# Macaron layer: soft mixture-of-experts feed-forwards around gated attention with decay

A Trainium2 kernel in raw Bass, and a series of changes to it. Each change is traced through the code, then its result is given.

Each feed-forward runs a routing, an expert and a combine stage, and each engine follows its own instruction stream, ordered against the others by semaphore counts. In the combine stage the sync engine loads stored logits into two alternating `lt` buffers, the vector engine adds the negated row maxima that the tensor engine spreads into `ps_r`, and the scalar engine takes exponentials chunk by chunk. These values are split into a float32r high part and a low part: the scalar engine writes the high parts, the vector and pool engines subtract to get the low parts, and the tensor engine sums the products in one PSUM bank per token tile. The expert outputs are split in the same way into the two halves of `eo`, one half per batch parity. The vector engine then normalises each tile, adds the input `x_in`, and the sync engine stores the result.

## The inputs

The reference program's inputs, by name, type and shape:

~~~text
L0_attn_x: float32 [4, 2048, 256]
L0_attn_W_q: float32 [256, 256]
L0_attn_W_k: float32 [256, 256]
L0_attn_W_v: float32 [256, 256]
L0_attn_W_g: float32 [256, 256]
L0_attn_W_o: float32 [256, 256]
L0_attn_log_decay: float32 [256]
L0_ffn_norm_g: float32 [256]
L0_ffn_norm_b: float32 [256]
L0_ffn_slot_g: float32 [256]
L0_ffn_slot_b: float32 [256]
L0_ffn_scale: float32 [1]
L0_ffn_slot_embeds: float32 [16, 64, 256]
L0_ffn_Wg: float32 [16, 256, 512]
L0_ffn_bg: float32 [16, 512]
L0_ffn_Wu: float32 [16, 256, 512]
L0_ffn_bu: float32 [16, 512]
L0_ffn_Wd: float32 [16, 512, 256]
L0_ffn_bd: float32 [16, 256]
~~~

## The kernel

This version passes the check below. Parts that the changes do not touch are left out, as marked.

~~~python
from contextlib import ExitStack
import concourse.bass as bass
from concourse import mybir
F32 = mybir.dt.float32
F32R = mybir.dt.float32r
ALU = mybir.AluOpType
ACT = mybir.ActivationFunctionType
AX_X = mybir.AxisListType.X
P = 128
B, T, D = 4, 2048, 256
E, S, F = 16, 64, 512
CHUNK = 32
EPS = 1e-5
KD = D // P
KF = F // P
SL = E * S
NSC = SL // P
GT = 4
GN = GT * P
NG = T // GN
BANK = 512
HB = SL // BANK
DMA = 16
class Scope:
# ... lines 25 to 27 left out
    def sb(self, name, shape, dt=F32):
        return self.ctx.enter_context(self.nc.sbuf_tensor(self.tag + name, shape, dt))
    def ps(self, name, shape):
        return self.ctx.enter_context(self.nc.psum_tensor(self.tag + name, shape, F32))
    def sem(self, name):
        self.sems.append(self.nc.alloc_semaphore(self.tag + name))
        return self.sems[-1]
# ... lines 35 to 38 left out
def rd(ap):
    return ap.bitcast(F32)
# ... lines 41 to 46 left out
def setup_stage(nc, c, prm):
    with ExitStack() as ctx:
# ... lines 49 to 62 left out
        LOADS = 8 + 2 * KD
# ... lines 64 to 66 left out
        def _(sp):
            sp.dma_start(emb[:, :, :], prm["slot_embeds"].rearrange("e s d -> (e s) d")
                         .rearrange("(t p) d -> p t d", p=P)).then_inc(loads, DMA)
            sp.dma_start(slot_g[:, :], row(prm["slot_g"])).then_inc(loads, DMA)
            sp.dma_start(slot_b[:, :], row(prm["slot_b"])).then_inc(loads, DMA)
            sp.dma_start(scale[:, :], row(prm["scale"])).then_inc(loads, DMA)
            sp.dma_start(norm_g[:, :], row(prm["norm_g"])).then_inc(loads, DMA)
            sp.dma_start(norm_b[:, :], row(prm["norm_b"])).then_inc(loads, DMA)
            for name, v in (("gain", "norm_g"), ("shift", "norm_b")):
                for k in range(KD):
                    sp.dma_start(c[name][:, k:k + 1], prm[v][k * P:(k + 1) * P].rearrange("(p a) -> p a", a=1))\
                      .then_inc(loads, DMA)
            for i, name in enumerate(("bg", "bu")):
                sp.dma_start(bias_rows[:, i, :], prm[name].rearrange("e (c p) -> (e c) p", p=P)).then_inc(loads, DMA)
            sp.wait_ge(loads, LOADS * DMA)
        @block.gpsimd
        def _(pool):
            pool.memset(c["ones"][:, :], 1.0).then_inc(const_done, 1)
            pool.memset(c["minus_half"][:, :], -0.5).then_inc(const_done, 1)
            pool.memset(c["ident"][:, :], 0.0).then_inc(ident_zero, 1)
            pool.wait_ge(ident_zero, 1)
            pool.affine_select(out=c["ident"][:, :], in_=c["ident"][:, :], compare_op=ALU.not_equal, fill=1.0,
                               base=0, pattern=[[-1, P]], channel_multiplier=1).then_inc(const_done, 1)
            pool.wait_ge(mv_done, NSC)
            pool.tensor_scalar(var_eps[:, :], mv[:, :, 1], 1.0, EPS, ALU.mult, ALU.add).then_inc(var_done, 1)
            pool.wait_ge(var_done, 1)
            pool.wait_ge(const_done, 3)
            pool.tensor_tensor(rstd[:, :], var_eps[:, :], c["minus_half"][:, 0:NSC], ALU.pow).then_inc(rstd_done, 1)
# ... lines 95 to 145 left out
        def _(act):
            for n in range(KD * HB):
                k, h = n // HB, n % HB
                act.wait_ge(tr_done, n + 1)
                act.activation(c["emb_hi"][:, k, h * BANK:(h + 1) * BANK], tr[n % 2][:, :], ACT.Copy).then_inc(hi_done, 1)
            act.wait_ge(bias_tr, 1)
            act.activation(c["biases"][:, :], tr[0][:, 0:2 * E * KF], ACT.Copy).then_inc(bias_done, 1)
def route_stage(nc, c, tag, x_in, slots, neg_row_max, logits_dram, xn_dram):
    with ExitStack() as ctx:
# ... lines 155 to 189 left out
        LAST = B * NG - 1
        HALF = NSC // 2
        def batches(eng, emit):
            emit(0, True, False)
            with eng.Fori(1, B - 1) as b:
                emit(b, True, True)
            emit(B - 1, True, True)
            emit(B, False, True)
        def exp_of(g, fill):
            return et if fill else lt[:, g, :, :]
        def exists(b, g, ahead):
            return not isinstance(b, int) or b * NG + g + ahead <= LAST
        @block.sync
# ... lines 203 to 260 left out
            def emit(b, fill, drain):
                for g in range(NG):
                    i = b * NG + g
                    if fill and exists(b, g, 2):
                        norm_scale(i + 2, g % 2)
                        normalize(i + 2, g % 2)
            batches(pool, emit)
        @block.vector
        def _(dve):
# ... lines 270 to 299 left out
            def negative_max(b, i, j, h, drain):
                dve.wait_ge(slot_max, HALF * i + 2 * (h + 1))
                if drain:
                    dve.wait_ge(exp_done, NSC * (j + 1))
                half = slice(h * HALF, (h + 1) * HALF)
                dve.tensor_reduce(neg_max[:, half], gmax[:, half, :], AX_X, ALU.max, negate=True).then_inc(max_done, 1)
# ... lines 306 to 331 left out
            def emit(b, fill, drain):
                for g in range(NG):
# ... lines 334 to 364 left out
                    if drain and g == NG - 1:
                        dve.wait_ge(exp_done, NSC * (j + 1))
                        dve.tensor_reduce(tsum[:, :], gsum[:, :, :], AX_X, ALU.add).then_inc(tsum_done, 1)
                        dve.wait_ge(tsum_done, 1 + b)
                        dve.reciprocal(inv[:, :], tsum[:, :]).then_inc(inv_done, 1)
                        dve.wait_ge(inv_done, b)
                        dve.wait_ge(inv_mm, 1 + HB * (b - 1))
                        dve.tensor_tensor(diag[:, :, :], c["ident"][:, :].unsqueeze(1).to_broadcast([P, NSC, P]),
# ... lines 373 to 395 left out
        def _(act):
            def transposed_hi(i, par, k):
                act.wait_ge(xT_tr, KD * i + k + 1)
                act.activation(xT_hi[par][:, k, :], ps_t[k][:, :], ACT.Copy).then_inc(xT_hi_done, 1)
            def logits_out(b, g, i, sc, drain):
                act.wait_ge(logit_mm, NSC * i + sc + 1)
                if drain:
                    act.wait_ge(exp_done, NSC * (i - NG) + sc + 1)
                    act.wait_ge(lt_stored[g], DMA * b)
                act.activation(lt[:, g, sc, :], ps_l[sc % 2][:, :], ACT.Identity,
                               bias=c["slot_shift"][:, sc:sc + 1]).then_inc(logit_out, 1)
            def exponentials(g, fill, chunks):
                for sc in chunks:
                    act.activation(exp_of(g, fill)[:, sc, :], lt[:, g, sc, :], ACT.Exp, bias=neg_max[:, sc:sc + 1],
                                   accum_out=gsum[:, sc, g:g + 1]).then_inc(exp_done, 1)
            act.sem_inc(inv_out, 1)
            for k in range(KD):
                transposed_hi(0, 0, k)
            def emit(b, fill, drain):
                for g in range(NG):
# ... lines 416 to 424 left out
                    if fill:
                        logits_out(b, g, i, 0, drain)
                        if late:
                            logits_out(b, g, i, 1, drain)
                    if fill and exists(b, g, 1):
                        for k in range(KD):
                            transposed_hi(i + 1, (g + 1) % 2, k)
                    if fill:
                        if not late:
                            logits_out(b, g, i, 1, drain)
                        for sc in range(2, NSC) if not drain else (2,):
                            logits_out(b, g, i, sc, drain)
                    if drain:
                        for t in range(GT):
                            if t == 0:
                                act.wait_ge(xback_loaded[g % 2], DMA * (j // 2 + 1))
                            act.wait_ge(dispatched, 1 + GT * j + max(t - 1, 0))
                            act.activation(xs_hi[t % 2][:, :], xback[g % 2][:, t, :], ACT.Copy).then_inc(xs_hi_done, 1)
                            for h in range(HB):
                                act.wait_ge(e_tr, 1 + HB * (GT * j + t) + h + 1)
                                act.activation(e_hi[t % 2][:, h * BANK:(h + 1) * BANK], ps_t[h][:, :],
                                               ACT.Copy).then_inc(e_hi_done, 1)
                            if fill:
                                for sc in ((3, 4), (5,), (6,), (7,) if g == NG - 1 else ())[t]:
# ... lines 449 to 453 left out
                        if g == NG - 1:
                            act.wait_ge(scaled, 1 + KD * HB * (b - 1))
                            for h in range(HB):
                                act.wait_ge(inv_mm, 1 + HB * (b - 1) + h + 1)
                                act.activation(inv_rows[:, h * BANK:(h + 1) * BANK], ps_t[h][:, :],
                                               ACT.Copy).then_inc(inv_out, 1)
                    if fill and g == NG - 1:
                        act.wait_ge(tsum_done, 1 + b)
                        act.wait_ge(e_tr, 1 + HB * GT * b * NG)
                        more = exists(b, g, 1)
                        if not more:
                            act.wait_ge(lt_stored[0], DMA * B)
# ... lines 466 to 468 left out
                    if drain and g == NG - 1:
                        for k in range(KD):
                            for h in range(HB):
                                act.wait_ge(scaled, 1 + KD * HB * (b - 1) + HB * k + h + 1)
                                half = slots[:, k, h * (E // HB):(h + 1) * (E // HB), b - 1, :]
                                act.activation(half, half, ACT.Identity, bias=c["shift"][:, k:k + 1],
                                               scale=c["gain"][:, k:k + 1]).then_inc(slots_done, 1)
            batches(act, emit)
        @block.tensor
        def _(pe):
# ... lines 479 to 526 left out
            for s in (dispatched, inv_mm, e_tr, row_tr):
                pe.sem_inc(s, 1)
            transpose_tokens(0, 0)
            def emit(b, fill, drain):
                for g in range(NG):
                    i = b * NG + g
                    j = i - NG
                    begin = isinstance(b, int) and b == 0 and g == 0
                    mm = (lambda sc: logits(i, g % 2, sc, begin)) if fill else (lambda sc: None)
                    nxt = fill and exists(b, g, 1)
                    late = fill and not drain and g > 0
                    mm(0)
                    if late:
                        transpose_row_max(i - 1)
                        mm(1)
                    if nxt:
                        pe.wait_ge(xT_lo_done, KD * (i + 1))
                        if not begin:
                            pe.wait_ge(row_max_done, i)
                        if drain:
                            pe.wait_ge(e_lo_done, 1 + HB * GT * j)
                            if g == 0:
                                pe.wait_ge(inv_out, 1 + HB * (b - 1))
                        transpose_tokens(i + 1, (g + 1) % 2)
                    if not late:
                        mm(1)
                    mm(2)
                    if drain and (fill or g == 0):
                        pe.wait_ge(exp_done, NSC * (j + 1))
                        if nxt:
                            pe.wait_ge(xT_lo_done, KD * (i + 2))
                        else:
                            pe.wait_ge(row_max_done, min(i, LAST + 1))
                            pe.wait_ge(e_lo_done, 1 + HB * GT * j)
                            if g == 0:
# ... lines 562 to 565 left out
                    for t in range(GT):
                        if drain:
                            pe.wait_ge(e_lo_done, 1 + HB * (GT * j + t + 1))
                            if t < GT - 1:
                                transpose_exp(j, g, t + 1, fill)
                            elif g == NG - 1:
                                pe.wait_ge(diag_done, b)
                                for h in range(HB):
                                    pe.matmul(ps_t[h][:, :], c["ones"][:, :],
                                              diag[:, h * (BANK // P):(h + 1) * (BANK // P), :],
                                              start=True, stop=True).then_inc(inv_mm, 1)
                            elif not fill:
                                pe.wait_ge(exp_done, NSC * (j + 2))
                                transpose_exp(j + 1, g + 1, 0, False)
                            dispatch(b, g, j, t)
                        if t < NSC - 5:
                            mm(5 + t)
                    if fill and (drain or g == NG - 1):
                        if nxt:
                            pe.wait_ge(xT_lo_done, KD * (i + 2))
                        if drain and g == NG - 1:
                            pe.wait_ge(inv_out, 1 + HB * b)
                        transpose_row_max(i)
            batches(pe, emit)
def expert_stage(nc, c, tag, prm, slots, eout, neg_row_max, max_rows_dram):
    with ExitStack() as ctx:
        al = Scope(nc, ctx, tag)
# ... lines 593 to 599 left out
        R = B * S
# ... lines 601 to 632 left out
            def emit(pair, first):
                for q in range(2):
                    e = 2 * pair + q
                    if not first:
                        sp.wait_ge(gate_lo, e - 1)
                        sp.wait_ge(up_lo, e - 1)
                        sp.wait_ge(down_lo, e - 1)
                    for n in "gu":
                        sp.dma_start(raw[n][q][:, :, :], w_src[n][e]).then_inc(gate_up_loaded[q], DMA)
                    sp.dma_start(raw["d"][q][:, :, :], w_src["d"][e]).then_inc(down_loaded[q], DMA)
                    if not first:
                        load_bias(e - 2, q, isinstance(pair, int) and pair == 1)
# ... lines 645 to 654 left out
        def _(pool):
            def emit(pair, first):
                for q in range(2):
                    e = 2 * pair + q
                    pool.wait_ge(gate_up_hi, 2 * (e + 1))
                    pool.tensor_tensor(lo["u"][q][:, :, :], raw["u"][q][:, :, :], rd(hi["u"][q][:, :, :]),
                                       ALU.subtract).then_inc(up_lo, 1)
                    if not first:
                        pool.wait_ge(down_mm, e - 1)
                    pool_wait(pool, c, down_loaded[q], DMA * (pair + 1))
                    pool.tensor_scalar(hi["d"][q][:, :, :], raw["d"][q][:, :, :], 1.0, 0.0, ALU.mult, ALU.add).then_inc(down_hi, 1)
                    pool.wait_ge(down_hi, e + 1)
                    pool.tensor_tensor(lo["d"][q][:, :, :], raw["d"][q][:, :, :], rd(hi["d"][q][:, :, :]),
                                       ALU.subtract).then_inc(down_lo, 1)
            pairs(pool, emit)
        @block.scalar
        def _(act):
            def weights_hi(e, pair, q, first):
# ... lines 673 to 675 left out
                for n in "gu":
                    act.activation(hi[n][q][:, :, :], raw[n][q][:, :, :], ACT.Copy).then_inc(gate_up_hi, 1)
                act.activation(in_hi[q][:, :, :].rearrange("p k (b s) -> p k b s", s=S), slots[:, :, e, :, :],
                               ACT.Copy).then_inc(in_hi_done, 1)
            nrm = neg_row_max[:, :, :, :].rearrange("p b g t -> p (b g t)")
            act.activation(max_parts[:, 0, :], nrm, ACT.Copy).then_inc(max_hi_done, 1)
            weights_hi(0, 0, 0, True)
            act.wait_ge(max_tr, 1)
            act.activation(max_rows[:, :], ps_m[:, 0:P], ACT.Copy).then_inc(max_out, 1)
            def emit(pair, first, last):
                for q in range(2):
# ... lines 687 to 696 left out
                    if not first:
                        act.wait_ge(down_mm, e - 1)
                    act.activation(h_hi[q][:, :, :], gel[q][:, :, :], ACT.Copy).then_inc(h_hi_done, 1)
            emit(0, True, False)
            with act.Fori(1, E // 2 - 1) as pair:
# ... lines 702 to 704 left out
        def _(dve):
# ... lines 706 to 714 left out
            def rows_out(e, pair, q):
                dve.wait_ge(down_mm, e + 1)
                dve.wait_ge(bd_loaded[q], DMA * (pair + 1))
                for b in range(B):
                    half = slice((b % 2) * S, (b % 2) * S + S)
                    dve.tensor_tensor(eout[q * S:(q + 1) * S, b, pair, :], ps_o[q][half, (b // 2) * D:(b // 2 + 1) * D],
                                      bd[q][half, :], ALU.add).then_inc(eout_done, 1)
            dve.sem_inc(eout_done, 1)
            dve.wait_ge(max_hi_done, 1)
            dve.tensor_tensor(max_parts[:, 1, :], neg_row_max[:, :, :, :].rearrange("p b g t -> p (b g t)"),
                              rd(max_parts[:, 0, :]), ALU.subtract).then_inc(max_lo_done, 1)
            parts_lo(0, 0)
            def emit(pair, first, last):
                for q in range(2):
                    e = 2 * pair + q
                    if not (last and q == 1):
                        parts_lo(e + 1, 1 - q)
                    for f in range(KF):
                        dve.wait_ge(gelu_done, KF * e + f + 1)
                        dve.scalar_tensor_tensor(out=gel[q][:, f, :], in0=ps_h[f][:, R:2 * R],
                                                 scalar=c["biases"][:, bass.ds(E * KF + e * KF + f, 1)],
                                                 in1=gel[q][:, f, :], op0=ALU.add, op1=ALU.mult).then_inc(hidden_out, 1)
                    dve.wait_ge(h_hi_done, e + 1)
                    dve.tensor_tensor(h_lo[q][:, :, :], gel[q][:, :, :], rd(h_hi[q][:, :, :]), ALU.subtract).then_inc(h_lo_done, 1)
                    if not (first and q == 0):
                        rows_out(e - 1, pair - 1 + q, 1 - q)
# ... lines 741 to 781 left out
                hidden(2 * pair, 0, False)
                down(2 * pair - 1, 1, False)
                hidden(2 * pair + 1, 1, False)
                down(2 * pair, 0, False)
            down(E - 1, 1, False)
def combine_stage(nc, c, tag, x_in, x_out, logits_dram, max_rows_dram, eout):
    NT = T // P
    W = 2 * D + 2
    LO = D + 2
    BY_POOL = (0, 2, 4, 6)
    BY_DVE = tuple(sc for sc in range(NSC) if sc not in BY_POOL)
    TAIL = 4
    AHEAD = 8
    LO_AHEAD = 4
    BEGIN = {0: [(t, 0) for t in range(GT - 1)],
             1: [(t, 1) for t in range(GT - 1)] + [(GT - 1, 0), (GT - 1, 1)]}
    with ExitStack() as ctx:
        al = Scope(nc, ctx, tag)
        lt = [al.sb(f"lt{i}", [P, NSC, GN]) for i in range(2)]
        e_hi, e_lo = al.sb("e_hi", [P, NSC, GN], F32R), al.sb("e_lo", [P, NSC, GN], F32R)
        xin = [al.sb(f"xin{i}", [P, GT, D]) for i in range(2)]
        xout = [al.sb(f"xout{i}", [P, GT, D]) for i in range(2)]
        eo = al.sb("eo", [P, 2, NSC, W], F32R)
        max_rows = [al.sb(f"max_rows{i}", [P, GN], F32R) for i in range(2)]
        ones = al.sb("ones", [P, P], F32R)
        half_inv = [al.sb(f"half_inv{t}", [P, 1]) for t in range(GT)]
        ps_r = [al.ps(f"ps_r{i}", [P, BANK]) for i in range(2)]
        ps_e = [al.ps(f"ps_e{i}", [P, BANK]) for i in range(2)]
        ps_y = [al.ps(f"ps_y{t}", [P, BANK]) for t in range(GT)]
        lt_loaded = [[al.sem(f"lt_loaded{i}{h}") for h in range(2)] for i in range(2)]
        rows_loaded = [al.sem(f"rows_loaded{i}") for i in range(2)]
        x_loaded = [al.sem(f"x_loaded{i}") for i in range(2)]
        stored = [al.sem(f"stored{i}") for i in range(2)]
        names = ("zeroed", "max_mm", "shifted", "exp_done", "hi_done", "lo_by_dve", "lo_by_pool",
                 "inv_done", "chunk_used", "mixed", "finished", "twos_done", "eo_hi_first", "eo_hi_done", "eo_lo_first",
                 "eo_lo_done", "half_read")
        (zeroed, max_mm, shifted, exp_done, hi_done, lo_by_dve, lo_by_pool,
         inv_done, chunk_used, mixed, finished, twos_done, eo_hi_first, eo_hi_done, eo_lo_first,
         eo_lo_done, half_read) = (al.sem(n) for n in names)
        block = ctx.enter_context(nc.Block())
        LAST = B * NG - 1
        def batches(eng, emit):
            emit(0)
            with eng.Fori(1, B - 1) as b:
                emit(b)
            emit(B - 1)
        def exists(b, g, ahead):
            return not isinstance(b, int) or b * NG + g + ahead <= LAST
        def known(b, g):
            return b * NG + g if isinstance(b, int) else B * NG
        @block.sync
        def _(sp):
            x_g = x_in.rearrange("b (g p t) d -> (b g) p t d", g=NG, t=GT)
            y_g = x_out.rearrange("b (g p t) d -> (b g) p t d", g=NG, t=GT)
            def load_logits(n, par, h):
                half = slice(h * NSC // 2, (h + 1) * NSC // 2)
                sp.dma_start(lt[par][:, half, :], logits_dram[n][:, half, :]).then_inc(lt_loaded[par][h], DMA)
            def load_max_rows(n, par):
                sp.dma_start(rd(max_rows[par][0:2, :]), max_rows_dram[:, n, :]).then_inc(rows_loaded[par], DMA)
            def load_x(n, par):
                sp.dma_start(xin[par][:, :, :], x_g[n]).then_inc(x_loaded[par], DMA)
            def store(n, par):
                sp.wait_ge(finished, GT * (n + 1))
                sp.dma_start(y_g[n], xout[par][:, :, :]).then_inc(stored[par], DMA)
            load_logits(0, 0, 0)
            sp.wait_ge(zeroed, 2)
            load_max_rows(0, 0)
            load_logits(0, 0, 1)
            load_max_rows(1, 1)
            load_x(0, 0)
            load_logits(1, 1, 0)
            load_logits(1, 1, 1)
            load_x(1, 1)
            def emit(b):
                for g in range(NG):
                    i = b * NG + g
                    if known(b, g) >= 1:
                        store(i - 1, (g + 1) % 2)
                        if exists(b, g, 1):
                            load_x(i + 1, (g + 1) % 2)
                    if exists(b, g, 2):
                        sp.wait_ge(max_mm, i + 1)
                        load_max_rows(i + 2, g % 2)
                        for h in range(2):
                            sp.wait_ge(lo_by_pool, len(BY_POOL) * i + (h + 1) * len(BY_POOL) // 2)
                            sp.sem_inc(half_read, 1)
                            sp.wait_ge(exp_done, NSC * i + (h + 1) * NSC // 2)
                            load_logits(i + 2, g % 2, h)
            batches(sp, emit)
            store(LAST, 1)
            for s in stored:
                sp.wait_ge(s, B * NG // 2 * DMA)
        @block.gpsimd
        def _(pool):
            def lo_part(n, par, sc):
                pool.wait_ge(hi_done, NSC * n + sc + 1)
                pool.tensor_tensor(e_lo[:, sc, :], lt[par][:, sc, :], rd(e_hi[:, sc, :]),
                                   ALU.subtract).then_inc(lo_by_pool, 1)
            def slot_out_lo(b, par, sc):
                pool.wait_ge(eo_hi_done, NSC * (b - 1) + sc + 1)
                pool.tensor_tensor(eo[:, par, sc, LO:W], eout[:, b, sc, :], rd(eo[:, par, sc, 0:D]),
                                   ALU.subtract).then_inc(eo_lo_done, 1)
            for par in range(2):
                pool.memset(rd(max_rows[par][:, :]), 0.0).then_inc(zeroed, 1)
            pool.memset(rd(ones[:, :]), 1.0).then_inc(twos_done, 1)
            pool.memset(rd(eo[:, :, :, D:LO]), 2.0).then_inc(twos_done, 1)
            def emit(b):
                for g in range(NG):
                    i = b * NG + g
                    for m, sc in enumerate(BY_POOL):
                        lo_part(i, g % 2, sc)
                        if exists(b, 0, NG) and m == 1:
                            for k in range(NSC // NG):
                                slot_out_lo(b + 1, (b + 1) % 2, NSC // NG * g + k)
            batches(pool, emit)
        @block.vector
        def _(dve):
            def shift(n, par, sc):
                if sc == 0:
                    dve.wait_ge(max_mm, n + 1)
                if sc % (NSC // 2) == 0:
                    dve.wait_ge(lt_loaded[par][sc // (NSC // 2)], DMA * (n // 2 + 1))
                dve.tensor_tensor(lt[par][:, sc, :], lt[par][:, sc, :], ps_r[par][:, :], ALU.add).then_inc(shifted, 1)
            def lo_part(n, par, sc):
                dve.wait_ge(hi_done, NSC * n + sc + 1)
                dve.tensor_tensor(e_lo[:, sc, :], ps_e[BY_DVE.index(sc) % 2][:, :], rd(e_hi[:, sc, :]),
                                  ALU.subtract).then_inc(lo_by_dve, 1)
            def finish(n, par, t, first):
                dve.wait_ge(mixed, GT * n + t + 1)
                dve.reciprocal(half_inv[t][:, :], ps_y[t][:, D:D + 1]).then_inc(inv_done, 1)
                if t == 0:
                    dve.wait_ge(x_loaded[par], DMA * (n // 2 + 1))
                    if not first:
                        dve.wait_ge(stored[par], DMA * (n // 2))
                dve.wait_ge(inv_done, GT * n + t + 1)
                dve.scalar_tensor_tensor(out=xout[par][:, t, :], in0=ps_y[t][:, 0:D], scalar=half_inv[t][:, :],
                                         in1=xin[par][:, t, :], op0=ALU.mult, op1=ALU.add).then_inc(finished, 1)
            shift(0, 0, 0)
            shift(0, 0, 1)
            for sc in range(NSC):
                dve.wait_ge(eo_hi_first, sc + 1)
                dve.tensor_tensor(eo[:, 0, sc, LO:W], eout[:, 0, sc, :], rd(eo[:, 0, sc, 0:D]), ALU.subtract)\
                   .then_inc(eo_lo_first, 1)
                if sc + 2 < AHEAD:
                    shift(0, 0, sc + 2)
                if sc < LO_AHEAD and sc in BY_DVE:
                    lo_part(0, 0, sc)
            def emit(b):
                for g in range(NG):
                    i = b * NG + g
                    n = known(b, g)
                    for sc in range(NSC):
                        nxt = (sc + AHEAD) // NSC
                        if exists(b, g, nxt):
                            shift(i + nxt, (g + nxt) % 2, (sc + AHEAD) % NSC)
                        nxt = (sc + LO_AHEAD) // NSC
                        if exists(b, g, nxt) and (sc + LO_AHEAD) % NSC in BY_DVE:
                            lo_part(i + nxt, (g + nxt) % 2, (sc + LO_AHEAD) % NSC)
                        if sc >= NSC - 2:
                            for t in range(1) if sc == NSC - 2 else range(1, GT):
                                finish(i, g % 2, t, n < 2)
            batches(dve, emit)
        @block.scalar
        def _(act):
            def first_out_hi(sc):
                act.activation(eo[:, 0, sc, 0:D], eout[:, 0, sc, :], ACT.Copy).then_inc(eo_hi_first, 1)
            def slot_out_hi(b, par, sc):
                act.activation(eo[:, par, sc, 0:D], eout[:, b, sc, :], ACT.Copy).then_inc(eo_hi_done, 1)
            def exponential(n, par, sc, first):
                act.wait_ge(shifted, NSC * n + sc + 1)
                if sc in BY_DVE:
                    k = BY_DVE.index(sc)
                    if not (first and k < 2):
                        act.wait_ge(lo_by_dve, len(BY_DVE) * n + k - 1)
                    act.activation(ps_e[k % 2][:, :], lt[par][:, sc, :], ACT.Exp).then_inc(exp_done, 1)
                else:
                    act.activation(lt[par][:, sc, :], lt[par][:, sc, :], ACT.Exp).then_inc(exp_done, 1)
            def hi_part(n, par, sc, first):
                act.wait_ge(exp_done, NSC * n + sc + 1)
                if not first:
                    if sc < TAIL:
                        act.wait_ge(chunk_used, TAIL * (n - 1) + sc + 1)
                    else:
                        act.wait_ge(mixed, GT * n)
                src = ps_e[BY_DVE.index(sc) % 2][:, :] if sc in BY_DVE else lt[par][:, sc, :]
                act.activation(e_hi[:, sc, :], src, ACT.Copy).then_inc(hi_done, 1)
            first_out_hi(0)
            exponential(0, 0, 0, True)
            def emit(b):
                for g in range(NG):
                    i = b * NG + g
                    for sc in range(NSC):
                        nxt = (sc + 1) // NSC
                        if exists(b, g, nxt):
                            exponential(i + nxt, (g + nxt) % 2, (sc + 1) % NSC, known(b, g) + nxt == 0)
                        if known(b, g) == 0 and sc + 1 < NSC:
                            first_out_hi(sc + 1)
                        hi_part(i, g % 2, sc, known(b, g) == 0)
                        if exists(b, 0, NG) and sc == TAIL - 1:
                            if g == 0 and known(b, g) > 0:
                                act.wait_ge(mixed, NT * b)
                            for k in range(NSC // NG):
                                slot_out_hi(b + 1, (b + 1) % 2, NSC // NG * g + k)
            batches(act, emit)
        @block.tensor
        def _(pe):
            def spread_max(n, par, first):
                pe.wait_ge(rows_loaded[par], DMA * (n // 2 + 1))
                if not first:
                    pe.wait_ge(shifted, NSC * (n - 1))
                pe.matmul(ps_r[par][:, :], ones[:, :], max_rows[par][:, :], start=True, stop=True).then_inc(max_mm, 1)
            def by_hi(n, bpar, t, sc):
                tile = slice(t * P, (t + 1) * P)
                pe.matmul(ps_y[t][:, 0:LO], e_hi[:, sc, tile], eo[:, bpar, sc, 0:LO], start=sc == 0, stop=False)
                return pe.matmul(ps_y[t][:, 0:D], e_hi[:, sc, tile], eo[:, bpar, sc, LO:W], start=False, stop=False)
            def by_lo(n, bpar, t, sc):
                tile = slice(t * P, (t + 1) * P)
                return pe.matmul(ps_y[t][:, 0:LO], e_lo[:, sc, tile], eo[:, bpar, sc, 0:LO], start=False, stop=sc == NSC - 1)
            def lo_ready(n, sc):
                if sc in BY_POOL:
                    pe.wait_ge(lo_by_pool, len(BY_POOL) * n + BY_POOL.index(sc) + 1)
                else:
                    pe.wait_ge(lo_by_dve, len(BY_DVE) * n + BY_DVE.index(sc) + 1)
            pe.wait_ge(twos_done, 2)
            spread_max(0, 0, True)
            spread_max(1, 1, True)
            def emit(b):
                for g in range(NG):
                    i = b * NG + g
                    bpar = b % 2
                    if g == 0 and known(b, g) > 0:
                        pe.wait_ge(eo_lo_done, NSC * b)
                    for sc in range(TAIL + 1):
                        pe.wait_ge(hi_done, NSC * i + sc + 1)
                        if known(b, g) == 0:
                            pe.wait_ge(eo_lo_first, sc + 1)
                        for t, k in BEGIN.get(sc, [(t, sc) for t in range(GT)]):
                            if k == 0 and known(b, g) > 0:
                                pe.wait_ge(finished, GT * (i - 1) + t + 1)
                            by_hi(i, bpar, t, k)
                        if sc >= 1:
                            lo_ready(i, sc - 1)
                            for t in range(GT):
                                mm = by_lo(i, bpar, t, sc - 1)
                            mm.then_inc(chunk_used, 1)
                    if exists(b, g, 2):
                        spread_max(i + 2, g % 2, False)
                    for t in range(GT):
                        for sc in range(TAIL + 1, NSC):
                            if t == 0:
                                pe.wait_ge(hi_done, NSC * i + sc + 1)
                                if known(b, g) == 0:
                                    pe.wait_ge(eo_lo_first, sc + 1)
                            by_hi(i, bpar, t, sc)
                        for sc in range(TAIL, NSC):
                            if t == 0:
                                lo_ready(i, sc)
                            mm = by_lo(i, bpar, t, sc)
                        mm.then_inc(mixed, 1)
            batches(pe, emit)
def attention_stage(nc, c, tag, prm, x_in, x_out):
    NGR = B * NG
    with ExitStack() as ctx:
# ... lines 1045 to 1065 left out
        def weights_block():
            with ExitStack() as wctx:
# ... lines 1068 to 1073 left out
                def _(sp):
                    for n in "qkvgo":
                        sp.dma_start(w_raw[n][:, :, :], prm["W_" + n].rearrange("(k p) d -> p k d", p=P)).then_inc(loaded, DMA)
                    sp.dma_start(ld[:, :], prm["log_decay"][0:1].rearrange("(a n) -> a n", a=1).to_broadcast([P, 1]))                      .then_inc(loaded, DMA)
                    sp.wait_ge(loaded, 6 * DMA)
                @block.gpsimd
                def _(pool):
                    pool.iota(steps[:, :], [[1, P]], base=0, channel_multiplier=-1,
                              allow_small_or_imprecise_dtypes=True).then_inc(steps_done, 1)
                    pool.wait_ge(a_step, 3)
                    blocks = mask[:, :].rearrange("p (c i) -> p c i", i=CHUNK)
                    pool.affine_select(out=mask[:, :], in_=mask[:, :], compare_op=ALU.is_ge, fill=0.0, base=0,
                                       pattern=[[1, P]], channel_multiplier=-1).then_inc(mask_done, 1)
                    pool.wait_ge(mask_done, 1)
                    pool.affine_select(out=blocks, in_=blocks, compare_op=ALU.is_ge, fill=0.0, base=0,
                                       pattern=[[-CHUNK, P // CHUNK], [0, CHUNK]], channel_multiplier=1).then_inc(mask_done, 1)
                @block.scalar
                def _(act):
                    act.wait_ge(z_step, 2)
                    act.activation(zcol[:, 2:3], zcol[:, 1:2], ACT.Exp, scale=-1.0).then_inc(a_step, 1)
                    act.wait_ge(a_step, 1)
                    act.activation(zcol[:, 3:4], zcol[:, 2:3], ACT.Ln, bias=c["ones"][:, 0:1]).then_inc(a_step, 1)
                    act.wait_ge(z_step, 5)
                    act.activation(mask[:, :], steps[:, :], ACT.Exp, scale=zcol[:, 4:5]).then_inc(a_step, 1)
                    for n, (w, k) in enumerate(jobs):
                        act.wait_ge(w_tr, n + 1)
                        act.activation(w_hi[w][:, k, :], ps[n][:, 0:D], ACT.Copy).then_inc(hi_done, 1)
                @block.vector
                def _(dve):
# ... lines 1103 to 1117 left out
                def _(pe):
                    pe.wait_ge(loaded, 6 * DMA)
                    for n, (w, k) in enumerate(jobs):
                        cols = slice(k * P, (k + 1) * P)
                        for j in range(KD):
                            if w == "m":
                                mm = pe.matmul(ps[n][:, 0:D], w_raw["q"][:, j, cols], w_raw["k"][:, j, :],
                                               start=j == 0, stop=j == KD - 1)
                            else:
                                mm = pe.transpose(ps[n][:, j * P:(j + 1) * P], w_raw[w][:, j, cols], c["ident"][:, :])
                        mm.then_inc(w_tr, 1)
# ... lines 1129 to 1152 left out
            def emit(g, q, before, ahead):
                if ahead == 2:
                    sp.wait_ge(base_done, g + 1)
                    sp.dma_start(xin[q][:, :, :], x_g[g + 2]).then_inc(x_loaded[q], DMA)
                if before:
                    sp.wait_ge(y_done, KD * g)
                    sp.dma_start(y_g[g - 1], xout[1 - q][:, :, :]).then_inc(stored[1 - q], DMA)
# ... lines 1160 to 1178 left out
            def emit(g, q, before, ahead):
                if ahead >= 1:
                    norm_scale(g + 1, 1 - q)
                    residual(g + 1, 1 - q, not before)
# ... lines 1183 to 1233 left out
            def emit(g, q, before, ahead):
                if ahead >= 1:
                    token_stats(g + 1, 1 - q)
                if ahead >= 1:
                    normalize(g + 1, 1 - q, not before)
                if before:
                    gated(g - 1, 1 - q)
                    gated_lo(g - 1)
                if ahead >= 1:
                    tokens_lo(g + 1, 1 - q)
                if before:
                    finish(g - 1, 1 - q, isinstance(g, int) and g <= 2)
                scores(g)
# ... lines 1247 to 1251 left out
        def _(act):
            def tokens_hi(g, q):
                for k in range(KD):
                    act.wait_ge(xT_tr, KD * g + k + 1)
                    act.activation(xT[q][:, k, :], ps_t[k][:, :], ACT.Copy).then_inc(xT_out, 1)
                for k in range(KD):
                    act.wait_ge(xT_out, KD * g + k + 1)
                    act.activation(xT_hi[q][:, k, :], xT[q][:, k, :], ACT.Copy).then_inc(xT_hi_done, 1)
            def gated_hi(g):
                for k in range(KD):
                    act.wait_ge(o_gated, KD * g + k + 1)
                    act.activation(o_hi[:, k, :], o[:, k, :], ACT.Copy).then_inc(o_hi_done, 1)
            tokens_hi(0, 0)
            def emit(g, q, before, ahead):
                for k in range(KD):
                    act.wait_ge(q_mm, KD * g + k + 1)
                    act.activation(qT[:, k, :], ps_q[k][:, :], ACT.Copy).then_inc(q_out, 1)
                if before:
                    gated_hi(g - 1)
                for k in range(KD):
                    act.wait_ge(gate_mm, KD * g + k + 1)
                    act.activation(gate[q][:, k, :], ps_g[k][:, :], ACT.Sigmoid).then_inc(gate_done, 1)
                if ahead >= 1:
                    tokens_hi(g + 1, 1 - q)
                for h in range(KD):
                    act.wait_ge(v_mm, KD * g + h + 1)
                    act.activation(v[:, 2 * h:2 * h + 2, :], ps_v[h][:, :].rearrange("p (t d) -> p t d", d=D),
                                   ACT.Copy).then_inc(v_out, 1)
            groups(act, emit)
            gated_hi(NGR - 1)
# ... lines 1282 to 1353 left out
def feed_forward(nc, c, tag, prm, x_in, x_out, scratch):
    with ExitStack() as ctx:
        neg_row_max = ctx.enter_context(nc.sbuf_tensor(tag + "neg_row_max", [P, B, NG, GT], F32))
        with nc.sbuf_tensor(tag + "slots", [P, KD, E, B, S], F32) as slots:
            route_stage(nc, c, tag + "r_", x_in, slots, neg_row_max, scratch["logits"], scratch["normalized"])
            eout = ctx.enter_context(nc.sbuf_tensor(tag + "eout", [P, B, NSC, D], F32, side="right"))
            expert_stage(nc, c, tag + "e_", prm, slots, eout, neg_row_max, scratch["max_rows"])
        combine_stage(nc, c, tag + "c_", x_in, x_out, scratch["logits"], scratch["max_rows"], eout)
def macaron_kernel(nc, prm, out):
    with ExitStack() as ctx:
# ... lines 1364 to 1368 left out
        scratch = {"logits": nc.dram_tensor("logits", (B * NG, P, NSC, GN), F32, kind="Internal").ap(),
                   "max_rows": nc.dram_tensor("max_rows", (2, B * NG, GN), F32, kind="Internal").ap(),
                   "normalized": nc.dram_tensor("normalized", (B * NG, P, GT, D), F32, kind="Internal").ap()}
        x_a = nc.dram_tensor("x_after_ffn", (B, T, D), F32, kind="Internal").ap()
        x_b = nc.dram_tensor("x_after_attention", (B, T, D), F32, kind="Internal").ap()
# ... lines 1374 to 1377 left out
_INS = {"x": "L0_attn_x", "W_q": "L0_attn_W_q", "W_k": "L0_attn_W_k", "W_v": "L0_attn_W_v", "W_g": "L0_attn_W_g",
# ... lines 1379 to 1382 left out
def kernel(**inputs):
# ... lines 1384 to 1389 left out
    for short, name in _INS.items():
        a = _np.ascontiguousarray(inputs[name])
        arrays[f"in_{name}"] = a
        prm[short] = nc.dram_tensor(f"in_{name}", a.shape, _mybir.dt.from_np(a.dtype), kind="ExternalInput").ap()
    out = nc.dram_tensor("out", (B, T, D), _mybir.dt.float32, kind="ExternalOutput").ap()
# ... lines 1395 to 1398 left out
~~~

## The check

Each version is built for the chip and then run in the instruction-level simulator with its race detector on. The run must end, and the outputs must be finite and agree with the reference within bounds. A version can fail by a data race (a PSUM bank conflict among them), a semaphore race, a deadlock, NaN or inf, wrong values, a read of memory that it has not written, or a refusal by the build. The simulator fills memory that was never written with NaN and refuses most reads of bytes that still belong to an earlier tile.

## Change 1, to the kernel above

~~~diff
--- before.py
+++ after.py
@@ -965,7 +965,7 @@
                         act.wait_ge(mixed, GT * n)
                 src = ps_e[BY_DVE.index(sc) % 2][:, :] if sc in BY_DVE else lt[par][:, sc, :]
                 act.activation(e_hi[:, sc, :], src, ACT.Copy).then_inc(hi_done, 1)
-            first_out_hi(0)
+            slot_out_hi(0, 0, 0)
             exponential(0, 0, 0, True)
             def emit(b):
                 for g in range(NG):
~~~

The scalar engine's first high-part copy, of chunk 0 of batch 0, is now issued through `slot_out_hi`, so it increments `eo_hi_done` instead of `eo_hi_first`. Two things are to be checked: whether `eo_hi_first` still reaches every count that the vector engine's opening loop waits for, and whether each `eo_hi_done` count in `slot_out_lo` still implies that the chunk it reads has been written.

In the kernel above eight `first_out_hi` calls raise `eo_hi_first`: one before `exponential(0, 0, 0, True)` and one for each `sc + 1 < NSC`. With the first one replaced, seven remain. The vector engine's opening loop waits for `eo_hi_first, sc + 1`, which is 8 at `sc == 7`, so its last trip can never pass. The seventh increment itself comes only in the scalar engine's trip `sc == 6`.

The pool engine meets the other place sooner. `eo_hi_done` is raised to 1 by the copy into `eo[:, 0, 0, 0:D]`. In group 0 the pool engine runs `lo_part` for chunks 0 and 2, the latter after `hi_done` 3, and then `slot_out_lo(1, 1, 0)`, whose wait is `NSC * (b - 1) + sc + 1`, or 1. That count is already there.

The copy that writes `eo[:, 1, 0, 0:D]` stands in the scalar trip `sc == TAIL - 1`, behind `exponential` of chunk 4, `first_out_hi(4)` and `hi_part` of chunk 3. The pool memset covers only `D:LO`. The subtraction therefore reads bytes of `eo` that this stage has not written and that still belong to an earlier tensor.

Verdict: it reads memory that it has not written, or goes out of bounds.

Result: the version read memory that it had not written, or went out of bounds.

~~~text
RuntimeError: Attempt to read data for sbuf tensor f1c_eo (id: 106) accessed memory that's potentially conflicting with
  - f1e_lo_d0 (line 29, 
~~~

## Change 2, to the kernel above

This one passes the check and is taken as given; a later change starts from it.

~~~diff
--- before.py
+++ after.py
@@ -813,10 +813,10 @@
         x_loaded = [al.sem(f"x_loaded{i}") for i in range(2)]
         stored = [al.sem(f"stored{i}") for i in range(2)]
         names = ("zeroed", "max_mm", "shifted", "exp_done", "hi_done", "lo_by_dve", "lo_by_pool",
-                 "inv_done", "chunk_used", "mixed", "finished", "twos_done", "eo_hi_first", "eo_hi_done", "eo_lo_first",
+                 "inv_done", "chunk_used", "mixed", "finished", "twos_done", "eo_hi_done", "eo_lo_first",
                  "eo_lo_done", "half_read")
         (zeroed, max_mm, shifted, exp_done, hi_done, lo_by_dve, lo_by_pool,
-         inv_done, chunk_used, mixed, finished, twos_done, eo_hi_first, eo_hi_done, eo_lo_first,
+         inv_done, chunk_used, mixed, finished, twos_done, eo_hi_done, eo_lo_first,
          eo_lo_done, half_read) = (al.sem(n) for n in names)
         block = ctx.enter_context(nc.Block())
         LAST = B * NG - 1
@@ -878,7 +878,7 @@
                 pool.tensor_tensor(e_lo[:, sc, :], lt[par][:, sc, :], rd(e_hi[:, sc, :]),
                                    ALU.subtract).then_inc(lo_by_pool, 1)
             def slot_out_lo(b, par, sc):
-                pool.wait_ge(eo_hi_done, NSC * (b - 1) + sc + 1)
+                pool.wait_ge(eo_hi_done, NSC * b + sc + 1)
                 pool.tensor_tensor(eo[:, par, sc, LO:W], eout[:, b, sc, :], rd(eo[:, par, sc, 0:D]),
                                    ALU.subtract).then_inc(eo_lo_done, 1)
             for par in range(2):
@@ -916,15 +916,14 @@
                 dve.wait_ge(inv_done, GT * n + t + 1)
                 dve.scalar_tensor_tensor(out=xout[par][:, t, :], in0=ps_y[t][:, 0:D], scalar=half_inv[t][:, :],
                                          in1=xin[par][:, t, :], op0=ALU.mult, op1=ALU.add).then_inc(finished, 1)
-            shift(0, 0, 0)
-            shift(0, 0, 1)
+            for sc in range(AHEAD):
+                shift(0, 0, sc)
             for sc in range(NSC):
-                dve.wait_ge(eo_hi_first, sc + 1)
+                dve.wait_ge(eo_hi_done, sc + 1)
                 dve.tensor_tensor(eo[:, 0, sc, LO:W], eout[:, 0, sc, :], rd(eo[:, 0, sc, 0:D]), ALU.subtract)\
                    .then_inc(eo_lo_first, 1)
-                if sc + 2 < AHEAD:
-                    shift(0, 0, sc + 2)
-                if sc < LO_AHEAD and sc in BY_DVE:
+            for sc in range(LO_AHEAD):
+                if sc in BY_DVE:
                     lo_part(0, 0, sc)
             def emit(b):
                 for g in range(NG):
@@ -943,8 +942,6 @@
             batches(dve, emit)
         @block.scalar
         def _(act):
-            def first_out_hi(sc):
-                act.activation(eo[:, 0, sc, 0:D], eout[:, 0, sc, :], ACT.Copy).then_inc(eo_hi_first, 1)
             def slot_out_hi(b, par, sc):
                 act.activation(eo[:, par, sc, 0:D], eout[:, b, sc, :], ACT.Copy).then_inc(eo_hi_done, 1)
             def exponential(n, par, sc, first):
@@ -965,7 +962,8 @@
                         act.wait_ge(mixed, GT * n)
                 src = ps_e[BY_DVE.index(sc) % 2][:, :] if sc in BY_DVE else lt[par][:, sc, :]
                 act.activation(e_hi[:, sc, :], src, ACT.Copy).then_inc(hi_done, 1)
-            first_out_hi(0)
+            for sc in range(NSC):
+                slot_out_hi(0, 0, sc)
             exponential(0, 0, 0, True)
             def emit(b):
                 for g in range(NG):
@@ -974,8 +972,6 @@
                         nxt = (sc + 1) // NSC
                         if exists(b, g, nxt):
                             exponential(i + nxt, (g + nxt) % 2, (sc + 1) % NSC, known(b, g) + nxt == 0)
-                        if known(b, g) == 0 and sc + 1 < NSC:
-                            first_out_hi(sc + 1)
                         hi_part(i, g % 2, sc, known(b, g) == 0)
                         if exists(b, 0, NG) and sc == TAIL - 1:
                             if g == 0 and known(b, g) > 0:
@@ -1009,12 +1005,12 @@
                 for g in range(NG):
                     i = b * NG + g
                     bpar = b % 2
-                    if g == 0 and known(b, g) > 0:
+                    if g == 0 and known(b, g) == 0:
+                        pe.wait_ge(eo_lo_first, NSC)
+                    elif g == 0:
                         pe.wait_ge(eo_lo_done, NSC * b)
                     for sc in range(TAIL + 1):
                         pe.wait_ge(hi_done, NSC * i + sc + 1)
-                        if known(b, g) == 0:
-                            pe.wait_ge(eo_lo_first, sc + 1)
                         for t, k in BEGIN.get(sc, [(t, sc) for t in range(GT)]):
                             if k == 0 and known(b, g) > 0:
                                 pe.wait_ge(finished, GT * (i - 1) + t + 1)
@@ -1030,8 +1026,6 @@
                         for sc in range(TAIL + 1, NSC):
                             if t == 0:
                                 pe.wait_ge(hi_done, NSC * i + sc + 1)
-                                if known(b, g) == 0:
-                                    pe.wait_ge(eo_lo_first, sc + 1)
                             by_hi(i, bpar, t, sc)
                         for sc in range(TAIL, NSC):
                             if t == 0:
~~~

## Change 3, to the kernel above

~~~diff
--- before.py
+++ after.py
@@ -1013,8 +1013,6 @@
                         pe.wait_ge(eo_lo_done, NSC * b)
                     for sc in range(TAIL + 1):
                         pe.wait_ge(hi_done, NSC * i + sc + 1)
-                        if known(b, g) == 0:
-                            pe.wait_ge(eo_lo_first, sc + 1)
                         for t, k in BEGIN.get(sc, [(t, sc) for t in range(GT)]):
                             if k == 0 and known(b, g) > 0:
                                 pe.wait_ge(finished, GT * (i - 1) + t + 1)
@@ -1030,8 +1028,6 @@
                         for sc in range(TAIL + 1, NSC):
                             if t == 0:
                                 pe.wait_ge(hi_done, NSC * i + sc + 1)
-                                if known(b, g) == 0:
-                                    pe.wait_ge(eo_lo_first, sc + 1)
                             by_hi(i, bpar, t, sc)
                         for sc in range(TAIL, NSC):
                             if t == 0:
~~~

Both tensor-engine waits on `eo_lo_first` are removed, so the first group's matmuls no longer wait for it explicitly. Two things are to be checked: whether the remaining waits order the vector engine's writes of `eo[:, 0, sc, LO:W]` before `by_hi` reads them for chunks 0 to `TAIL`, and whether they do so for the later chunks in the second loop.

`by_hi` reads `eo[:, bpar, sc, LO:W]` in its second matmul, and for batch 0 the vector engine writes those columns in its opening loop. In `emit`, before chunk 0, the tensor engine now waits only for `hi_done` 1. `hi_part` of chunk 0 follows `exponential` of chunk 1, which waits for `shifted` 2, the increment of `shift(0, 0, 1)`. The subtraction of chunk 0 is the next vector instruction after that `shift`. No other wait helps: the ones on `finished` and `eo_lo_done` are skipped when `known(b, g)` is 0, and `lo_ready` comes later.

Chunks 1 to `TAIL` miss by the same step. `hi_done` at `sc + 1` rests on the `shift` of chunk `sc + 1`, issued in vector trip `sc - 1`, after the subtraction of chunk `sc - 1` only.

Before the second loop `spread_max(2, ...)` waits for `shifted` 8, set in trip 5, which covers chunk 5. `hi_done` 7 rests on that same count, so chunk 6 is open. `hi_done` 8 rests on `shift(1, 1, 0)`, behind the whole opening loop, so chunk 7 is covered. The first unordered read is the low part of chunk 0 in `eo`, at the first tile.

Verdict: it fails with a data race.

Result: the version failed with a data race.

~~~text
RaceCondition: Single-core race (core 0)
READ(f1c_eo) without proper synchronization with prior op WRITE(f1c_eo) which is DVE instruction #786, but this READ is only synchronized with DVE instructions through #785.
Prior Instruction I-7013 : DVE TensorTensor wait:S[f1c_eo_hi_first]>=1 out=[dt.float32r@f1c_eo_set+258:[[8224, 128], [1, 256]]] in=[dt.float32@f1eout_set:[[8192, 128], [1, 256]], dt.float32@f1c_eo_set:[[8224, 128], [1, 256]]] op=AluOpType.subtract  update:S[f1c_eo_lo_first]++1
Current Instruction I-8410 :  PE Matmult out=[dt.float32@f1c_ps_y0_set:[[512, 128], [1, 256]]] in=[dt.float32r@f1c_eo_set+258:[[8224, 128], [1, 256]], dt.float32r@f1c_e_hi_set:[[4096, 128], [1, 128]]] start_tensor_calc=False stop_tensor_calc=False tile_size=(128, 128) tile_position=(0, 0) 
  F
~~~

## Change 4, on top of change 2

This one passes the check and is taken as given; later changes start from it.

~~~diff
--- before.py
+++ after.py
@@ -890,9 +890,8 @@
                     i = b * NG + g
                     for m, sc in enumerate(BY_POOL):
                         lo_part(i, g % 2, sc)
-                        if exists(b, 0, NG) and m == 1:
-                            for k in range(NSC // NG):
-                                slot_out_lo(b + 1, (b + 1) % 2, NSC // NG * g + k)
+                        if exists(b, 0, NG) and m < NSC // NG:
+                            slot_out_lo(b + 1, (b + 1) % 2, NSC // NG * g + m)
             batches(pool, emit)
         @block.vector
         def _(dve):
@@ -973,11 +972,10 @@
                         if exists(b, g, nxt):
                             exponential(i + nxt, (g + nxt) % 2, (sc + 1) % NSC, known(b, g) + nxt == 0)
                         hi_part(i, g % 2, sc, known(b, g) == 0)
-                        if exists(b, 0, NG) and sc == TAIL - 1:
-                            if g == 0 and known(b, g) > 0:
+                        if exists(b, 0, NG) and sc % (NSC // 2) == NSC // 2 - 1:
+                            if g == 0 and sc < NSC // 2 and known(b, g) > 0:
                                 act.wait_ge(mixed, NT * b)
-                            for k in range(NSC // NG):
-                                slot_out_hi(b + 1, (b + 1) % 2, NSC // NG * g + k)
+                            slot_out_hi(b + 1, (b + 1) % 2, NSC // NG * g + sc // (NSC // 2))
             batches(act, emit)
         @block.tensor
         def _(pe):
~~~

## Change 5, on top of change 4

~~~diff
--- before.py
+++ after.py
@@ -793,8 +793,6 @@
     TAIL = 4
     AHEAD = 8
     LO_AHEAD = 4
-    BEGIN = {0: [(t, 0) for t in range(GT - 1)],
-             1: [(t, 1) for t in range(GT - 1)] + [(GT - 1, 0), (GT - 1, 1)]}
     with ExitStack() as ctx:
         al = Scope(nc, ctx, tag)
         lt = [al.sb(f"lt{i}", [P, NSC, GN]) for i in range(2)]
@@ -864,7 +862,6 @@
                         load_max_rows(i + 2, g % 2)
                         for h in range(2):
                             sp.wait_ge(lo_by_pool, len(BY_POOL) * i + (h + 1) * len(BY_POOL) // 2)
-                            sp.sem_inc(half_read, 1)
                             sp.wait_ge(exp_done, NSC * i + (h + 1) * NSC // 2)
                             load_logits(i + 2, g % 2, h)
             batches(sp, emit)
@@ -1009,10 +1006,10 @@
                         pe.wait_ge(eo_lo_done, NSC * b)
                     for sc in range(TAIL + 1):
                         pe.wait_ge(hi_done, NSC * i + sc + 1)
-                        for t, k in BEGIN.get(sc, [(t, sc) for t in range(GT)]):
-                            if k == 0 and known(b, g) > 0:
+                        for t in range(GT):
+                            if sc == 0 and known(b, g) > 0:
                                 pe.wait_ge(finished, GT * (i - 1) + t + 1)
-                            by_hi(i, bpar, t, k)
+                            by_hi(i, bpar, t, sc)
                         if sc >= 1:
                             lo_ready(i, sc - 1)
                             for t in range(GT):
~~~

The `BEGIN` table is dropped so every `by_hi` tile of a chunk is issued in plain order, and the increment of `half_read` is removed. Two things are to be checked: whether the vector engine can finish all `GT` tiles of the previous group before the tensor engine issues any later chunk, and whether the waits on `lo_by_pool` and `exp_done` alone protect `lt` from `load_logits`.

At chunk 0 of group `i` the tensor engine now waits in turn for `finished` at `4(i - 1) + 1` to `4i` before issuing chunk 1. The vector engine issues these in trips 6 and 7 of group `i - 1`. Ahead of the last three stands `lo_part` of chunk 3 of group `i`, which waits for `hi_done` `8i + 4`. That `hi_part` needs `chunk_used` `4i`, and the four increments per group come from the tensor engine's first loop of group `i - 1`. The exponentials before it need `lo_by_dve` up to `4i`, met in vector trip 3. `mixed` up to `4i` also comes from group `i - 1`. No step needs a later chunk of group `i`, so all four waits are met.

`half_read` is raised by the sync engine and no line in the stage waits for it, so its increment ordered nothing. For half 0, `lo_by_pool` at `4i + 2` means that chunks 0 and 2 have been read by the pool engine, and, through `hi_done`, by `hi_part`. `exp_done` at `8i + 4` ends the exponentials of chunks 0 to 3; odd chunks are read later from `ps_e`. Half 1 has `4i + 4` and `8i + 8`. `lt` is free at each reload.

Verdict: it passes the check.

Result: the version passed the check.

## Change 6, on top of change 4

~~~diff
--- before.py
+++ after.py
@@ -793,8 +793,6 @@
     TAIL = 4
     AHEAD = 8
     LO_AHEAD = 4
-    BEGIN = {0: [(t, 0) for t in range(GT - 1)],
-             1: [(t, 1) for t in range(GT - 1)] + [(GT - 1, 0), (GT - 1, 1)]}
     with ExitStack() as ctx:
         al = Scope(nc, ctx, tag)
         lt = [al.sb(f"lt{i}", [P, NSC, GN]) for i in range(2)]
@@ -813,11 +811,9 @@
         x_loaded = [al.sem(f"x_loaded{i}") for i in range(2)]
         stored = [al.sem(f"stored{i}") for i in range(2)]
         names = ("zeroed", "max_mm", "shifted", "exp_done", "hi_done", "lo_by_dve", "lo_by_pool",
-                 "inv_done", "chunk_used", "mixed", "finished", "twos_done", "eo_hi_done", "eo_lo_first",
-                 "eo_lo_done", "half_read")
+                 "inv_done", "chunk_used", "mixed", "finished", "twos_done", "eo_hi_done", "eo_lo_done")
         (zeroed, max_mm, shifted, exp_done, hi_done, lo_by_dve, lo_by_pool,
-         inv_done, chunk_used, mixed, finished, twos_done, eo_hi_done, eo_lo_first,
-         eo_lo_done, half_read) = (al.sem(n) for n in names)
+         inv_done, chunk_used, mixed, finished, twos_done, eo_hi_done, eo_lo_done) = (al.sem(n) for n in names)
         block = ctx.enter_context(nc.Block())
         LAST = B * NG - 1
         def batches(eng, emit):
@@ -864,7 +860,6 @@
                         load_max_rows(i + 2, g % 2)
                         for h in range(2):
                             sp.wait_ge(lo_by_pool, len(BY_POOL) * i + (h + 1) * len(BY_POOL) // 2)
-                            sp.sem_inc(half_read, 1)
                             sp.wait_ge(exp_done, NSC * i + (h + 1) * NSC // 2)
                             load_logits(i + 2, g % 2, h)
             batches(sp, emit)
@@ -920,7 +915,7 @@
             for sc in range(NSC):
                 dve.wait_ge(eo_hi_done, sc + 1)
                 dve.tensor_tensor(eo[:, 0, sc, LO:W], eout[:, 0, sc, :], rd(eo[:, 0, sc, 0:D]), ALU.subtract)\
-                   .then_inc(eo_lo_first, 1)
+                   .then_inc(eo_lo_done, 1)
             for sc in range(LO_AHEAD):
                 if sc in BY_DVE:
                     lo_part(0, 0, sc)
@@ -1003,16 +998,14 @@
                 for g in range(NG):
                     i = b * NG + g
                     bpar = b % 2
-                    if g == 0 and known(b, g) == 0:
-                        pe.wait_ge(eo_lo_first, NSC)
-                    elif g == 0:
-                        pe.wait_ge(eo_lo_done, NSC * b)
+                    if g == 0:
+                        pe.wait_ge(eo_lo_done, NSC * (b + 1))
                     for sc in range(TAIL + 1):
                         pe.wait_ge(hi_done, NSC * i + sc + 1)
-                        for t, k in BEGIN.get(sc, [(t, sc) for t in range(GT)]):
-                            if k == 0 and known(b, g) > 0:
+                        for t in range(GT):
+                            if sc == 0 and known(b, g) > 0:
                                 pe.wait_ge(finished, GT * (i - 1) + t + 1)
-                            by_hi(i, bpar, t, k)
+                            by_hi(i, bpar, t, sc)
                         if sc >= 1:
                             lo_ready(i, sc - 1)
                             for t in range(GT):
~~~

`BEGIN` and `half_read` are dropped, and the vector engine's first-batch low parts now count on `eo_lo_done`, which the pool engine also increments. Two things are to be checked: whether `eo_lo_done` reaching `NSC` in batch 0 can only mean that all eight vector subtractions are complete, and whether the `finished` waits at chunk 0 can all be met before the tensor engine goes on.

In batch 0 the tensor engine waits for `eo_lo_done` at `NSC * (b + 1)`, or 8. The vector engine raises it eight times, after eight `shift` calls. The pool engine raises it in `slot_out_lo(1, 1, 0)`, after `lo_part` of chunk 0 and `eo_hi_done` 9. That copy is in scalar trip 3 of group 0. Up to there the scalar engine needs `shifted` 5 at most; chunks 1 and 3 skip the `lo_by_dve` wait through `first and k < 2`. All eight `shift` calls precede the subtractions, so nothing places this pool increment behind the eighth subtraction. Seven vector increments and one pool increment also make 8, and the wait does not tell the two apart.

At chunk 0 the `finished` waits can be met: `finish` of group `i - 1` needs `mixed` up to `4i`, and the `lo_part` of chunk 3 before it needs `chunk_used` `4i`, both from group `i - 1`.

On a chip the data would still be right: after seven subtractions only chunk 7 is open, and it is read after `hi_done` 8, behind the chunk 5 exponential and its `lo_by_dve` 1, which follows the eighth. The ambiguous count on `eo_lo_done` is itself a semaphore race.

Verdict: it fails with a semaphore race.

Result: the version failed with a semaphore race.

~~~text
SemaphoreRace: PE (I-8389) waits for semaphore $123 f1c_eo_lo_done >= 8, which can be met by DVE (I-7000) (incremented it to 1), DVE (I-7002) (incremented it to 2), DVE (I-7004) (incremented it to 3), DVE (I-7006) (incremented it to 4), DVE (I-7008) (incremented it to 5), DVE (I-7010) (incremented it to 6), DVE (I-7012) (incremented it to 7), DVE (I-7014) (incremented it to 8) and also by DVE (I-7000) (incremented it to 1), DVE (I-7002) (incremented it to 2), DVE (I-7004) (incremented it to 3), DVE (I-7006) (incremented it to 4), DVE (I-7008) (incremented it to 5), DVE (I-7010) (incremented it to 6), DVE (I-7012) (incremented it to 7), Pool (I-6640) (incremented it to 9): on hardware the wait may pass after either.
~~~
